# A change to a kernel

A Trainium2 kernel in Tile for eight cores. Each change is traced through the code before it is run; then its result is given, and at the end why.

## The inputs

From the reference program:

~~~python
kernel_name = 'mk_flamingo_gated_d1_seqx_r4_a3a7af'
~~~

The reference program's inputs, by name, type and shape, before any split over the cores:

~~~text
x: bfloat16 [16, 256, 256]
ctx_1024: bfloat16 [16, 256, 256]
g_xattn: bfloat16 [1]
g_ffn: bfloat16 [1]
L0_xattn_wq: bfloat16 [256, 256]
L0_xattn_wk: bfloat16 [256, 256]
L0_xattn_wv: bfloat16 [256, 256]
L0_ffn_Wg: bfloat16 [8, 256]
L0_ffn_W1: bfloat16 [8, 704, 256]
L0_ffn_W2: bfloat16 [8, 704, 256]
L0_ffn_W3: bfloat16 [8, 256, 704]
~~~

## The kernel

This version passes the check below.

~~~python
import concourse.bass as bass
from concourse import mybir
from concourse.dve_ops import TENSOR_MUL_SAT, TENSOR_SCALAR_MUL_SAT
from concourse.libnrt import ArmIdentity, fabric_of
F32 = mybir.dt.float32
BF = mybir.dt.bfloat16
FH = mybir.dt.float16
I32 = mybir.dt.int32
U32 = mybir.dt.uint32
AF = mybir.ActivationFunctionType
ALU = mybir.AluOpType
AX = mybir.AxisListType
ET = mybir.EngineType
GROUPS = [list(range(8))]
BIG = 3.0e38
def input_shard_spec():
    ax = ("core_a", "core_b", "hbm")
    return {
        "x": (ax, None, None),
        "ctx_1024": (ax, None, None),
        "L0_ffn_W1": (ax, None, None),
        "L0_ffn_W2": (ax, None, None),
        "L0_ffn_W3": (ax, None, None),
    }
def chip_arms():
    arms = {}
    for k in range(128):
        a = ArmIdentity(k, n=128)
        arms[a.logical] = a
    return arms
def kernel(tc, ins, outs):
    nc = tc.nc
    x_d, c_d = ins["x"], ins["ctx_1024"]
    w1_d, w2_d, w3_d = ins["L0_ffn_W1"], ins["L0_ffn_W2"], ins["L0_ffn_W3"]
    out_d = outs[0]
    V, A, G, T, SP = nc.vector, nc.scalar, nc.gpsimd, nc.tensor, nc.sync
    arms, fab = chip_arms(), fabric_of(None)
    def root_of(arm):
        t = arms[arm.logical - arm.logical % 8].pa
        return t, fab.reachable_engines(arm.pa.rid, arm.pa.se_id, t.rid, t.se_id)
    with tc.sbuf_pool(name="sb", bufs=1) as sb, tc.psum_pool(name="ps", bufs=1) as pp:
        def tl(name, shape, dt, **kw):
            return sb.tile(shape, dt, name=name, **kw)
        bank = [pp.tile([128, 512], F32, name=f"bank{i}") for i in range(8)]
        def bv(i, dt=F32):
            return bank[i][:] if dt == F32 else bank[i][:].bitcast(dt)
        cyc = [0, 1, 2, 3, 4, 5]
        def nxt():
            i = cyc.pop(0)
            cyc.append(i)
            return i
        with tc.manual_schedule(engines={ET.PE, ET.Activation, ET.DVE, ET.Pool}):
            wc = tl("wc", [128, 11, 256], BF, tag="r3")
            w3 = tl("w3", [128, 2, 704], BF, tag="r0")
            gx = tl("gx", [128, 2], BF)
            wg = tl("wg", [8, 256], BF)
            def warm(n, i=None):
                for _ in range(n):
                    T.matmul(bv(7)[:, 64:512] if i is None else bv(i), lhsT=zz[:, 0:128], rhs=zz[:, 0:448 if i is None else 512], start=True, stop=True)
            wqk = tl("wqk", [128, 3, 2, 256], BF, tag="r2")
            xb = tl("xb", [128, 2, 2, 256], BF)
            cb = tl("cb", [128, 2, 2, 256], BF)
            for i, nm in ((0, "L0_xattn_wq"), (1, "L0_xattn_wk")):
                (SP, A)[i].dma_start(out=wqk[:, i, :, :], in_=ins[nm][:, :].rearrange("(t p) h -> p t h", p=128))
            A.dma_start(out=cb[:].rearrange("p b j d -> p b (j d)"), in_=c_d[:, :, :].rearrange("b (p j) d -> p b (j d)", j=2))
            SP.dma_start(out=wc[:, 1:6, :], in_=w1_d[0, 0:640, :].rearrange("(p j) d -> p j d", j=5))
            A.dma_start(out=xb[:].rearrange("p b j d -> p b (j d)"), in_=x_d[:, :, :].rearrange("b (p j) d -> p b (j d)", j=2))
            SP.dma_start(out=wqk[:, 2, :, :], in_=ins["L0_xattn_wv"][:, :].rearrange("(t p) h -> p t h", p=128))
            SP.dma_start(out=wc[:, 6:11, :], in_=w2_d[0, 0:640, :].rearrange("(p j) d -> p j d", j=5))
            SP.dma_start(out=w3[:], in_=w3_d[0, :, :].rearrange("(t p) h -> p t h", p=128))
            cs, xs = [cb[:, b] for b in range(2)], [xb[:, b] for b in range(2)]
            idb = tl("idb", [128, 128], BF)
            idh = tl("idh", [128, 128], FH)
            ones = tl("ones", [128, 128], BF)
            tri = tl("tri", [128, 128], BF)
            io256 = tl("io256", [128, 256], BF)
            io512 = tl("io512", [128, 512], FH)
            io8 = tl("io8", [128, 8], F32)
            iof = tl("iof", [128, 512], F32, tag="q1")
            zz = tl("zz", [128, 512], BF)
            mh = tl("mh", [128, 4], F32)
            z8 = tl("z8", [128, 8], F32)
            ci = tl("ci", [128, 4], I32)
            wT = tl("wT", [128, 22, 128], BF)
            w3T = tl("w3T", [128, 6, 2, 128], BF)
            WT1 = tl("WT1", [128, 8, 1536], BF)
            WT2 = tl("WT2", [128, 8, 1280], BF)
            W3 = tl("W3", [128, 8, 1536], BF)
            ev = tl("ev", [128, 7, 2, 2, 256], BF)
            V.memset(zz[:], 0.0)
            V.memset(mh[:], -0.5)
            V.memset(z8[:], 0.0)
            for i, v in enumerate((1, 2, 256, 768)):
                V.memset(ci[:, i:i + 1], v)
            dum = tl("dum", [128, 2], F32)
            A.activation(out=dum[:], in_=mh[:, 0:2], func=AF.Tanh)
            G.memset(ones[:], 1.0)
            G.affine_select(out=idb[:], in_=ones[:], compare_op=ALU.is_equal, fill=0.0, base=0,
                            pattern=[[1, 128]], channel_multiplier=-1)
            G.dma_start(out=wg[:], in_=ins["L0_ffn_Wg"][:, :])
            G.dma_start(out=wc[0:64, 0, :], in_=w1_d[0, 640:704, :])
            G.dma_start(out=wc[64:128, 0, :], in_=w2_d[0, 640:704, :])
            G.memset(w3T[64:128, 5, :, :], 0.0)
            G.dma_start(out=gx[:, 0:1], in_=ins["g_xattn"][:].unsqueeze(0).broadcast_to([128, 1]))
            G.dma_start(out=gx[:, 1:2], in_=ins["g_ffn"][:].unsqueeze(0).broadcast_to([128, 1]))
            G.tensor_copy(out=idh[:], in_=idb[:])
            G.affine_select(out=tri[:], in_=ones[:], compare_op=ALU.is_ge, fill=0.0, base=0,
                            pattern=[[1, 128]], channel_multiplier=-1)
            for i in range(6):
                T.matmul(bv(i), lhsT=zz[:, 0:128], rhs=zz[:], start=True, stop=True)
            why = "a group has 256 tokens and 512 pairs"
            _, cr = nc.values_load_multi_w_load_instructions(
                ci[0:1, 0:4], engines=(ET.Activation, ET.DVE, ET.PE), min_val=1, max_val=768, skip_runtime_bounds_check_because=why)
            c1, c2, c256, c768 = cr
            gs = tl("gs", [8, 1], F32)
            wgc = tl("wgc", [8, 256], BF)
            wgf = tl("wgf", [8, 256], F32, tag="io512")
            wgh = tl("wgh", [8, 2, 256], BF)
            wgT = tl("wgT", [128, 2, 2, 8], BF)
            A.activation(out=wgc[:], in_=wg[:], func=AF.Identity, scale=-1.0 / 256, accum_out=gs[:])
            A.activation(out=wgh[:, 0, :], in_=wg[:], func=AF.Identity, bias=gs[:])
            th = tl("th", [128, 2], F32)
            G.tensor_scalar(out=wgf[:], in0=wg[:], scalar1=gs[:], scalar2=None, op0=ALU.add)
            G.tensor_tensor(out=wgh[:, 1, :], in0=wgf[:], in1=wgh[:, 0, :], op=ALU.subtract)
            wcoll = tc.collective(replica_groups=GROUPS, shared_outs=[WT1[:], WT2[:], W3[:]], sems=3, stream="w")
            wcc = wcoll.__enter__()
            def w_tr(blocks, p):
                for i, (t, j) in enumerate(blocks):
                    T.transpose(p[:, i * 128:(i + 1) * 128], wc[:, j, t * 128:(t + 1) * 128], idb[:])
            def w_out(eng, o0, n, p):
                eng(out=wT[:, o0:o0 + n, :].rearrange("p j q -> p (j q)"), in_=p[:, 0:n * 128])
            wqkT = tl("wqkT", [128, 3, 2, 256], BF, tag="r1")
            cx = [tl(f"cx{b}", [128, 2, 2, 2, 128], BF) for b in range(2)]
            def tr_qkv(i, p):
                for ht in range(2):
                    for dt in range(2):
                        T.transpose(p[:, ht * 256 + dt * 128: ht * 256 + dt * 128 + 128],
                                    wqk[:, i, dt, ht * 128:(ht + 1) * 128], idb[:])
            def tr_cx(b, w, p):
                src = (cs[b], xs[b])[w]
                for dt in range(2):
                    for j in range(2):
                        o = ((w * 2 + dt) * 2 + j) * 128
                        T.transpose(p[:, o:o + 128], src[:, j, dt * 128:(dt + 1) * 128], idb[:])
            def cx_out(b, w, p):
                A.copy(out=cx[b][:, w, :, :, :].rearrange("p t j q -> p (t j q)"), in_=p[:, w * 512:w * 512 + 512])
            for i, bk in ((1, 1), (0, 2)):
                tr_qkv(i, bv(bk, BF)[:, 0:512])
                V.tensor_copy(out=wqkT[:, i, :, :].rearrange("p a b -> p (a b)"), in_=bv(bk, BF)[:, 0:512])
            warm(1, 6)
            pm = [bv(m)[:, 0:256] for m in (4, 7)]
            for m in range(2):
                for k in range(2):
                    T.matmul(pm[m], lhsT=wqkT[:, 1, k, m * 128:(m + 1) * 128], rhs=wqkT[:, 0, k, :], start=k == 0, stop=k == 1)
            tr_cx(0, 0, bv(3, BF))
            tr_cx(1, 0, bv(0, BF))
            st = tl("st", [128, 4, 6], F32)
            mv = tl("mv", [128, 4, 2], F32)
            rs = tl("rs", [128, 4], F32)
            ms = tl("ms", [128, 2], F32)
            Mh = tl("Mh", [128, 2, 2, 256], BF, tag="q0")
            def x_stat(*qs):
                for q in qs:
                    V.bn_stats(out=st[:, q, :], in_=xs[q // 2][:, q % 2, :])
            def x_agg(b):
                for q in (b * 2, b * 2 + 1):
                    V.bn_aggr(out=mv[:, q, :], in_=st[:, q, :])
            def x_rs(b):
                r = rs[:, b * 2:b * 2 + 2]
                V.tensor_scalar(out=r, in0=mv[:, b * 2:b * 2 + 2, 1], scalar1=1e-5, scalar2=None, op0=ALU.add)
                G.tensor_tensor(out=r, in0=r, in1=mh[:, 0:2], op=ALU.pow)
            for m in range(2):
                V.tensor_reduce(out=ms[:, m:m + 1], in_=pm[m], axis=AX.X, op=ALU.add)
            V.tensor_scalar(out=ms[:], in0=ms[:], scalar1=-1.0 / 256, scalar2=None, op0=ALU.mult)
            V.tensor_copy(out=cx[0][:, 0, :, :, :].rearrange("p t j q -> p (t j q)"), in_=bv(3, BF)[:, 0:512])
            for m in range(2):
                A.activation(out=Mh[:, 0, m, :], in_=pm[m], func=AF.Identity, bias=ms[:, m:m + 1])
            for m in range(2):
                V.scalar_tensor_tensor(out=Mh[:, 1, m, :], in0=pm[m], scalar=ms[:, m:m + 1],
                                       in1=Mh[:, 0, m, :], op0=ALU.add, op1=ALU.subtract)
            for t in range(2):
                w_tr([(t, j) for j in range(1, 6)], bv(1 + t, BF))
            w_tr([(0, 0), (1, 0)], bv(6, BF)[:, 768:1024])
            w_out(A.copy, 7, 5, bv(2, BF))
            for dt in range(2):
                for j in range(2):
                    T.transpose(bv(5, BF)[:, (dt * 2 + j) * 128:(dt * 2 + j) * 128 + 128], xs[0][:, j, dt * 128:(dt + 1) * 128], idb[:])
            w_out(V.tensor_copy, 2, 5, bv(1, BF))
            V.tensor_copy(out=cx[0][:, 1, :, :, :].rearrange("p t j q -> p (t j q)"), in_=bv(5, BF)[:, 0:512])
            cx_out(1, 0, bv(0, BF))
            w_out(A.copy, 0, 2, bv(6, BF)[:, 768:1024])
            tr_qkv(2, bv(6, BF)[:, 0:512])
            for hl in range(2):
                for dt in range(2):
                    T.transpose(bv(6, BF)[:, 512 + (hl * 2 + dt) * 8:512 + (hl * 2 + dt) * 8 + 8], wgh[:, hl, dt * 128:(dt + 1) * 128], idb[0:8, 0:8])
            x_stat(0, 1)
            winc1 = wcc.remote_dma_broadcast_einops(
                WT1[:], wT[:, 0:12, :].rearrange("p j q -> p (j q)"), remote_sem=wcc.sems[0], repeat="R p f -> S p R f")
            GW = [tl(f"GW{b}", [128, 2, 2, 256], BF) for b in range(2)]
            vv = [tl(f"vv{b}", [128, 2, 256], FH) for b in range(2)]
            Pt = [tl(f"P{b}", [128, 2, 256], FH) for b in range(2)]
            nb = [tl(f"nb{b}", [128, 2], F32) for b in range(2)]
            sm = [tl(f"sm{b}", [128, 2], F32) for b in range(2)]
            wu = tl("wu", [128, 2, 16], BF)
            vw = [tl(f"vw{b}", [128, 2, 2, 8], FH) for b in range(2)]
            pGv = [bv(i).rearrange("p (m d) -> p m d", m=2) for i in (3, 0)]
            pv = [bv(4 + b) for b in range(2)]
            plv = [[bv(1)[:, 0:256], bv(2)[:, 0:256]], [bv(0)[:, 0:256], bv(1)[:, 0:256]]]
            pu = bv(6)[:, 128:144]
            def gw_mm(b):
                for m in range(2):
                    n = 0
                    for hl in range(2):
                        for k in range(2):
                            T.matmul(pGv[b][:, m, :], lhsT=Mh[:, hl, k, m * 128:(m + 1) * 128],
                                     rhs=cx[b][:, 0, k, :, :].rearrange("p j q -> p (j q)"), start=n == 0, stop=n == 3)
                            n += 1
            def gw_hi(b):
                A.copy(out=GW[b][:, 0, :, :], in_=pGv[b])
            def gw_lo(b):
                V.tensor_tensor(out=GW[b][:, 1, :, :], in0=pGv[b], in1=GW[b][:, 0, :, :], op=ALU.subtract)
            def logits(b, hl):
                for j in range(2):
                    for k in range(2):
                        T.matmul(plv[b][j], lhsT=cx[b][:, 1, k, j, :], rhs=GW[b][:, hl, k, :], start=hl + k == 0, stop=hl + k == 2)
            def s_red(b, j):
                V.tensor_reduce(out=nb[b][:, j:j + 1], in_=plv[b][j], axis=AX.X, op=ALU.max)
            def s_exp(b, j):
                V.scalar_tensor_tensor(out=nb[b][:, j:j + 1], in0=nb[b][:, j:j + 1], scalar=-1.0,
                                       in1=rs[:, b * 2 + j:b * 2 + j + 1], op0=ALU.mult, op1=ALU.mult)
                A.activation(out=Pt[b][:, j, :], in_=plv[b][j], func=AF.Exp, bias=nb[b][:, j:j + 1],
                             scale=rs[:, b * 2 + j:b * 2 + j + 1], accum_out=sm[b][:, j:j + 1])
            def vw_evac(b):
                ps = bv(6 + b)
                V.tensor_copy(out=vw[b][:, 0, :, :].rearrange("p j e -> p (j e)"), in_=ps[:, 0:16])
                V.tensor_tensor(out=vw[b][:, 1, :, :].rearrange("p j e -> p (j e)"), in0=ps[:, 0:16],
                                in1=vw[b][:, 0, :, :].rearrange("p j e -> p (j e)"), op=ALU.subtract)
            def pv_mm(b):
                for j in range(2):
                    for k in range(2):
                        T.matmul(pv[b][:, j * 256:(j + 1) * 256], lhsT=cx[b][:, 0, k, j, :], rhs=wqk[:, 2, k, :], start=k == 0, stop=k == 1)
            def vv_out(b):
                A.copy(out=vv[b][:].rearrange("p j d -> p (j d)"), in_=pv[b])
            def vw_mm(b):
                ps = bv(6 + b)
                for j in range(2):
                    n = 0
                    for k in range(2):
                        for hl in range(2):
                            T.matmul(ps[:, j * 8:j * 8 + 8], lhsT=cx[b][:, 0, k, j, :], rhs=wu[:, hl, k * 8:k * 8 + 8], start=n == 0, stop=n == 3)
                            n += 1
            gw_mm(0)
            gw_hi(0)
            A.copy(out=wqkT[:, 2, :, :].rearrange("p a b -> p (a b)"), in_=bv(6, BF)[:, 0:512])
            tr_cx(1, 1, bv(7, BF))
            gw_mm(1)
            gw_hi(1)
            gw_lo(0)
            V.tensor_copy(out=wgT[:].rearrange("p a b c -> p (a b c)"), in_=bv(6, BF)[:, 512:544])
            x_agg(0)
            x_rs(0)
            x_stat(2)
            logits(0, 0)
            logits(0, 1)
            s_red(0, 0)
            s_red(0, 1)
            G.iota(iof[:], pattern=[[1, 512]], base=1, channel_multiplier=0,
                   allow_small_or_imprecise_dtypes=True)
            G.tensor_scalar(out=io8[:], in0=iof[:, 0:8], scalar1=-1.0, scalar2=None, op0=ALU.add)
            G.tensor_copy(out=io256[:], in_=iof[:, 0:256])
            G.tensor_copy(out=io512[:], in_=iof[:])
            cx_out(1, 1, bv(7, BF))
            A.activation(out=th[:], in_=gx[:], func=AF.Tanh)
            s_exp(0, 0)
            s_exp(0, 1)
            for m in range(2):
                n = 0
                for k in range(2):
                    for hl in range(2):
                        T.matmul(pu[:, m * 8:m * 8 + 8], lhsT=wqkT[:, 2, k, m * 128:(m + 1) * 128], rhs=wgT[:, hl, k, :],
                                 start=n == 0, stop=n == 3)
                        n += 1
            V.tensor_copy(out=wu[:, 0, :], in_=pu)
            V.tensor_tensor(out=wu[:, 1, :], in0=pu, in1=wu[:, 0, :], op=ALU.subtract)
            w_tr([(0, j) for j in range(6, 11)], bv(3, BF))
            w_out(A.copy, 12, 5, bv(3, BF))
            pv_mm(0)
            vw_mm(0)
            w_tr([(1, j) for j in range(6, 11)], bv(7, BF))
            gw_lo(1)
            logits(1, 0)
            logits(1, 1)
            w3p, w3q = bv(5, BF), bv(0, BF)[:, 0:512]
            def w3_tr(js):
                for j in js:
                    for dt in range(2):
                        o = (j * 2 + dt) * 128
                        if j < 4:
                            T.transpose(w3p[:, o:o + 128], w3[:, dt, 0:640].rearrange("p (q j) -> p j q", j=5)[:, j, :], idb[:])
                        elif j == 4:
                            T.transpose(w3q[:, o - 1024:o - 896], w3[:, dt, 0:640].rearrange("p (q j) -> p j q", j=5)[:, j, :], idb[:])
                        else:
                            T.transpose(w3q[0:64, o - 1024:o - 896], w3[:, dt, 640:704], idb[:])
            def w3_out(a, n, eng):
                if a < 4:
                    eng(out=w3T[:, a:a + n, :, :].rearrange("p j t q -> p (j t q)"), in_=w3p[:, a * 256:(a + n) * 256])
                else:
                    eng(out=w3T[:, 4, :, :].rearrange("p t q -> p (t q)"), in_=w3q[:, 0:256])
                    eng(out=w3T[0:64, 5, :, :].rearrange("p t q -> p (t q)"), in_=w3q[0:64, 256:512])
            def w3_send():
                wi = wcc.remote_dma_broadcast_einops(
                    W3[:], w3T[:].rearrange("p j t q -> p (j t q)"), remote_sem=wcc.sems[2], repeat="R p f -> S p R f")
                wcc.wait_inc(wcc.sems[0], winc1, acquire=[WT1[:]])
                wcc.wait_inc(wcc.sems[1], winc2, acquire=[WT2[:]])
                wcc.wait_inc(wcc.sems[2], wi, acquire=[W3[:]])
                wcoll.__exit__(None, None, None)
            PT = [tl(f"PT{b}", [128, 2, 2, 128], FH) for b in range(2)]
            x1 = [tl(f"x1_{b}", [128, 2, 256], F32) for b in range(2)]
            xtb = [tl(f"xtb{b}", [128, 2, 256], BF) for b in range(2)]
            S = [tl(f"S{b}", [128, 2, 8, 256], BF) for b in range(2)]
            rank = [tl(f"rank{b}", [128, 24], F32) for b in range(2)]
            oh = [tl(f"oh{b}", [128, 2, 2, 8], BF) for b in range(2)]
            wts = [tl(f"wts{b}", [128, 2, 2], F32) for b in range(2)]
            po_ = [None, None]
            mx8 = [tl(f"mx8{b}", [128, 2, 8], F32) for b in range(2)]
            ix8 = [tl(f"ix8{b}", [128, 2, 8], U32) for b in range(2)]
            msk = [tl(f"msk{b}", [128, 2, 8], BF) for b in range(2)]
            posm = [tl(f"posm{b}", [128, 2, 8], F32) for b in range(2)]
            st2 = [tl(f"st2{b}", [128, 2, 6], F32) for b in range(2)]
            mv2 = [tl(f"mv2{b}", [128, 2, 2], F32) for b in range(2)]
            rs2 = [tl(f"rs2{b}", [128, 2], F32) for b in range(2)]
            nbm = [tl(f"nbm{b}", [128, 2], F32) for b in range(2)]
            nbi = [tl(f"nbi{b}", [128, 2, 8], I32) for b in range(2)]
            bas = [tl(f"bas{b}", [128, 8], F32) for b in range(2)]
            def st_scale(b, j):
                V.reciprocal(out=sm[b][:, j:j + 1], in_=sm[b][:, j:j + 1])
                V.tensor_scalar(out=Pt[b][:, j, :], in0=Pt[b][:, j, :], scalar1=sm[b][:, j:j + 1], scalar2=th[:, 0:1],
                                op0=ALU.mult, op1=ALU.mult)
            pPT = [[bv(2, FH)[:, 0:256], bv(5, FH)[:, 256:512]], [bv(2, FH)[:, 0:256], bv(2, FH)[:, 256:512]]]
            def st_tr(b, j):
                for kt in range(2):
                    T.transpose(pPT[b][j][:, kt * 128:kt * 128 + 128], Pt[b][:, j, kt * 128:(kt + 1) * 128], idh[:])
            def st_pt(b, j, eng):
                eng(out=PT[b][:, j, :, :].rearrange("p a c -> p (a c)"), in_=pPT[b][j])
            def st_pv(b):
                po_[b] = [bv((4, 5)[b])[:, 0:256], bv((3, 5)[b])[:, 256:512]]
                ps = bv(6 + b)
                for j in range(2):
                    o = ps[:, 16 + j * 8:24 + j * 8]
                    n = 0
                    for k in range(2):
                        for hl in range(2):
                            T.matmul(o, lhsT=cx[b][:, 1, k, j, :], rhs=wgT[:, hl, k, :], start=n == 0, stop=False)
                            n += 1
                    for kt in range(2):
                        for hl in range(2):
                            n += 1
                            T.matmul(o, lhsT=PT[b][:, j, kt, :], rhs=vw[b][:, hl, kt, :], start=False, stop=n == 8)
            def st_pvo(b):
                po = po_[b]
                for j in range(2):
                    T.matmul(po[j], lhsT=idb[:], rhs=xs[b][:, j, :], start=True, stop=False)
                    for kt in range(2):
                        T.matmul(po[j], lhsT=PT[b][:, j, kt, :], rhs=vv[b][:, kt, :], start=False, stop=kt == 1)
            def st_top(b):
                ps = bv(6 + b)
                for j in range(2):
                    V.max(out=mx8[b][:, j, :], in_=ps[:, 16 + j * 8:24 + j * 8])
                for j in range(2):
                    V.max_index(out=ix8[b][:, j, :], in_max=mx8[b][:, j, :], in_values=ps[:, 16 + j * 8:24 + j * 8])
            def st_oh(b):
                V.tensor_tensor(out=oh[b][:], in0=io8[:].unsqueeze(1).unsqueeze(1).broadcast_to([128, 2, 2, 8]),
                                in1=ix8[b][:, :, 0:2].unsqueeze(3).broadcast_to([128, 2, 2, 8]), op=ALU.is_equal)
                V.tensor_tensor(out=msk[b][:], in0=oh[b][:, :, 0, :], in1=oh[b][:, :, 1, :], op=ALU.add)
            def st_rank(b):
                ps = bv(6 + b)
                T.matmul(ps[:, 32:40], lhsT=tri[:], rhs=msk[b][:, 0, :], start=True, stop=True)
                T.matmul(ps[:, 40:48], lhsT=tri[:], rhs=msk[b][:, 1, :], start=True, stop=False)
                T.matmul(ps[:, 40:48], lhsT=ones[:], rhs=msk[b][:, 0, :], start=False, stop=True)
                for j in range(2):
                    T.matmul(ps[:, 48:56], lhsT=ones[:], rhs=msk[b][:, j, :], start=j == 0, stop=j == 1)
            def st_stat(b):
                for j in range(2):
                    V.bn_stats(out=st2[b][:, j, :], in_=po_[b][j])
            def st_agg(b):
                for j in range(2):
                    V.bn_aggr(out=mv2[b][:, j, :], in_=st2[b][:, j, :])
                V.tensor_scalar(out=rs2[b][:], in0=mv2[b][:, :, 1], scalar1=1e-5, scalar2=None, op0=ALU.add)
                G.tensor_tensor(out=rs2[b][:], in0=rs2[b][:], in1=mh[:, 0:2], op=ALU.pow)
            def st_pos(b):
                ps = bv(6 + b)
                V.tensor_tensor(out=posm[b][:], in0=ps[:, 32:48].rearrange("p (j e) -> p j e", j=2), in1=msk[b][:], op=ALU.mult)
                V.tensor_scalar(out=nbi[b][:, 0, :], in0=ps[:, 48:56], scalar1=1.0, scalar2=None, op0=ALU.max)
            def st_rcopy(b):
                A.copy(out=rank[b][:], in_=bv(6 + b)[:, 32:56])
            def st_nbm(b):
                V.scalar_tensor_tensor(out=nbm[b][:], in0=mv2[b][:, :, 0], scalar=-1.0, in1=rs2[b][:], op0=ALU.mult, op1=ALU.mult)
            def st_xtb(b, js=(0, 1)):
                for j in js:
                    if b == 1 or j == 0:
                        V.tensor_scalar(out=xtb[b][:, j, :], in0=po_[b][j], scalar1=rs2[b][:, j:j + 1], scalar2=nbm[b][:, j:j + 1],
                                        op0=ALU.mult, op1=ALU.add)
                        continue
                    A.activation(out=xtb[b][:, j, :], in_=po_[b][j], func=AF.Identity, bias=nbm[b][:, j:j + 1], scale=rs2[b][:, j:j + 1])
            def st_x1(b):
                if b == 0:
                    for j in range(2):
                        A.copy(out=x1[b][:, j, :], in_=po_[b][j])
                else:
                    A.copy(out=x1[b][:].rearrange("p j d -> p (j d)"), in_=bv(5))
            def st_bas(b):
                cnt = rank[b][:, 16:24]
                V.tensor_tensor_scan(out=bas[b][:], data0=cnt, data1=z8[:], initial=0.0, op0=ALU.add, op1=ALU.add)
                V.tensor_tensor(out=bas[b][:], in0=bas[b][:], in1=cnt, op=ALU.subtract)
                V.tensor_copy(out=nbi[b][:, 1, :], in_=bas[b][:])
                V.scalar_tensor_tensor(out=wts[b][:], in0=mx8[b][:, :, 0:2], scalar=th[:, 1:2],
                                       in1=rs2[b][:].unsqueeze(2).broadcast_to([128, 2, 2]), op0=ALU.mult, op1=ALU.mult)
            def st_S(b, eng, es):
                for e in es:
                    for j in range(2):
                        eng.tensor_scalar(out=S[b][:, j, e, :], in0=io256[:], scalar1=posm[b][:, j, e:e + 1], scalar2=None, op0=ALU.is_equal)
            def load_regs(b, row, engines, lo, hi):
                r = []
                for i in range(2):
                    _, q = nc.values_load_multi_w_load_instructions(
                        nbi[b][0:1, row, i * 4:i * 4 + 4], engines=engines, min_val=lo, max_val=hi, skip_runtime_bounds_check_because=why)
                    r += list(q)
                return r
            def set_shapes(b, en):
                n = load_regs(b, 0, (en.engine,), 1, 256)
                for i in (0, 4):
                    if en is T:
                        T.move_shape([T.shape_register(b * 8 + i + q) for q in range(4)],
                                     [[(c1, n[i + q]), (c1, c1), (c1, c1), (c1, c1)] for q in range(4)])
                    else:
                        en.move_shape([en.shape_register(b * 16 + i + q) for q in range(4)],
                                      [[(c1, n[i + q]), (c256, c2), (c1, c1), (c1, c1)] for q in range(4)])
                        en.move_shape([en.shape_register(b * 16 + 8 + i + q) for q in range(4)],
                                      [[(c1, n[i + q]), (c768, c2), (c1, c1), (c1, c1)] for q in range(4)])
            hp = [tl(f"h{e}", [128, 6, 3, 256], BF, tag=f"r{e}") for e in range(5)]
            hs = [hp[e // 3][:, :, e % 3, :] for e in range(15)]
            yT = [tl(f"yT{b}", [128, 2, 768], BF, tag=f"GW{b}") for b in range(2)]
            Sw = []
            swT = [tl(f"swT{b}", [128, 4, 2, 128], BF, tag=f"q{b}") for b in range(2)]
            yv = [None, None]
            pos = [tl(f"pos{b}", [128, 2, 2], F32) for b in range(2)]
            tmp = tl("tmp", [128, 2, 2, 8], F32)
            xgs = {}
            def gather(g, e, bk=None, full=False):
                Rn = T.shape_register(g * 8 + e)
                p = bv(nxt() if bk is None else bk).rearrange("p (t n) -> p t n", t=2)
                for dt in range(2):
                    for j in range(2):
                        T.matmul(p[:, dt, :].shape_from_register(Rn), lhsT=xtb[g][:, j, dt * 128:(dt + 1) * 128],
                                 rhs=S[g][:, j, e, :].shape_from_register(Rn), start=j == 0, stop=j == 1)
                xg = tl("xg", [128, 2, 256], BF, tag="xg", bufs=12)
                R = A.shape_register(g * 16 + e)
                if full:
                    A.copy(out=xg[:], in_=p)
                else:
                    A.activation(out=xg[:].shape_from_register(R), in_=p.shape_from_register(R), func=AF.Copy)
                xgs[g, e] = xg
            def ffn_m(g, e, up):
                Rn = T.shape_register(g * 8 + e)
                xg = xgs[g, e]
                h = hs[(g * 8 + e) % 15]
                for pr in range(3):
                    p = bv(nxt()).rearrange("p (q n) -> p q n", q=2)
                    for q in range(2):
                        i = pr * 2 + q
                        for k in range(2):
                            if i == 5:
                                lw = WT1[:, e, k * 128 + 64 * up:k * 128 + 64 * up + 128]
                            elif up:
                                lw = WT2[:, e, (k * 5 + i) * 128:(k * 5 + i + 1) * 128]
                            else:
                                lw = WT1[:, e, (2 + k * 5 + i) * 128:(3 + k * 5 + i) * 128]
                            T.matmul(p[:, q, :].shape_from_register(Rn), lhsT=lw, rhs=xg[:, k, :].shape_from_register(Rn), start=k == 0, stop=k == 1)
                    hv = h[:, pr * 2:pr * 2 + 2, 0:256]
                    if up:
                        R2 = V.shape_register(g * 16 + 8 + e)
                        V.custom_op(TENSOR_MUL_SAT, out=hv.shape_from_register(R2), in0=p.shape_from_register(V.shape_register(g * 16 + e)),
                                    in1=hv.shape_from_register(R2), s0=BIG, s1=-BIG)
                    else:
                        A.activation(out=hv.shape_from_register(A.shape_register(g * 16 + 8 + e)),
                                     in_=p.shape_from_register(A.shape_register(g * 16 + e)), func=AF.Silu)
            def gate(g, e):
                ffn_m(g, e, 0)
            def up(g, e):
                ffn_m(g, e, 1)
            ysem = tc.alloc_semaphore("ysem")
            def ffn_b(g, es, base):
                for e in es:
                    Rn = T.shape_register(g * 8 + e)
                    Wv = W3[:, e, :].rearrange("p (j t q) -> p j t q", t=2, q=128)
                    i = nxt()
                    p = bv(i).rearrange("p (t n) -> p t n", t=2)
                    for dt in range(2):
                        for blk in range(6):
                            T.matmul(p[:, dt, :].shape_from_register(Rn), lhsT=Wv[:, blk, dt, :],
                                     rhs=hs[(g * 8 + e) % 15][:, blk, 0:256].shape_from_register(Rn), start=blk == 0, stop=blk == 5)
                    with tc.tile_critical(name="y_out", done={(ysem, 1): [bank[i], yT[g]]}):
                        V.custom_op(TENSOR_SCALAR_MUL_SAT, out=yT[g][:, :, bass.ds(base[e], 256)].shape_from_register(V.shape_register(g * 16 + 8 + e)),
                                    in0=p.shape_from_register(V.shape_register(g * 16 + e)),
                                    s0=1.0, s1=1.0, imm2=BIG).then_inc(ysem, 1)
            def sw_pos(g):
                t = rank[g][:, 0:16].rearrange("p (j e) -> p j e", j=2)
                G.tensor_tensor(out=t, in0=t, in1=bas[g][:].unsqueeze(1).broadcast_to([128, 2, 8]), op=ALU.add)
                G.tensor_tensor(out=tmp[:], in0=t.unsqueeze(2).broadcast_to([128, 2, 2, 8]), in1=oh[g][:], op=ALU.mult)
                for w in (4, 2):
                    G.tensor_tensor(out=tmp[:, :, :, 0:w], in0=tmp[:, :, :, 0:w], in1=tmp[:, :, :, w:2 * w], op=ALU.add)
                G.tensor_tensor(out=pos[g][:].unsqueeze(3), in0=tmp[:, :, :, 0:1], in1=tmp[:, :, :, 1:2], op=ALU.add)
            def sw_build(g, j):
                if not Sw:
                    t = tl("Sw", [128, 2, 2, 2, 512], BF, tag="S0")
                    Sw.extend(t[:, q] for q in range(2))
                for k in range(2):
                    V.tensor_scalar(out=Sw[g][:, k, j, :], in0=io512[:], scalar1=pos[g][:, j, k:k + 1], scalar2=wts[g][:, j, k:k + 1],
                                    op0=ALU.is_equal, op1=ALU.mult)
                G.tensor_tensor(out=Sw[g][:, 0, j, :], in0=Sw[g][:, 0, j, :], in1=Sw[g][:, 1, j, :], op=ALU.add)
            def sw_tr(g, engs):
                for hf in range(2):
                    p = bv(nxt(), BF)[:, 0:512]
                    for j in range(2):
                        for s in range(2):
                            c = (s * 2 + j) * 128
                            T.transpose(p[:, c:c + 128], Sw[g][:, 0, j, (hf * 2 + s) * 128:(hf * 2 + s + 1) * 128], idb[:])
                    engs[hf](out=swT[g][:, hf * 2:hf * 2 + 2, :, :].rearrange("p a b c -> p (a b c)"), in_=p)
            def y_tr(g):
                yv[g] = tl(f"yv{g}", [128, 4, 256], BF, tag=("cb", "cx0")[g])
                for s in range(4):
                    p = bv(nxt(), BF)[:, 0:256]
                    for dt in range(2):
                        T.transpose(p[:, dt * 128:(dt + 1) * 128], yT[g][:, dt, s * 128:(s + 1) * 128], idb[:])
                    (V.tensor_copy if s % 2 == 0 else A.copy)(out=yv[g][:, s, :], in_=p)
            def combine(g, j):
                po = bv(nxt())[:, 0:256]
                for s in range(4):
                    T.matmul(po, lhsT=swT[g][:, s, j, :], rhs=yv[g][:, s, :], start=s == 0, stop=s == 3)
                res = tl(f"res{g}_{j}", [128, 256], BF, tag=("P0", "P1", "vv0", "vv1")[g * 2 + j])
                V.tensor_tensor(out=res[:], in0=po, in1=x1[g][:, j, :], op=ALU.add)
                return res
            ov = out_d[:, :, :].rearrange("(r b) (p j) d -> b j p r d", b=2, j=2)
            def send(g, pieces):
                res = [combine(g, j) for j in range(2)]
                for arm in tc.SwitchCoreId([ET.Pool], n=128):
                    r = arm.logical % 8
                    if r == 0:
                        cc.wait_entry_barrier(synchronizes=[ev[:]])
                        tot = sum(bin(root_of(arms[arm.logical + q])[1]).count("1") for q in range(1, 8))
                        for j, p0, p1, sem in pieces:
                            cc.wait_inc(cc.sems[sem], tot, acquire=[ev[p0:p1, :, g, j, :]])
                        continue
                    t, m = root_of(arm)
                    for j, p0, p1, sem in pieces:
                        cc.remote_dma(ev[p0:p1, r - 1, g, j, :], res[j][p0:p1, :], remote_sem=cc.sems[sem],
                                      pid=t.pnc, routing_id=t.rid, dma_engine_mask=m)
                for j in range(2):
                    A.dma_start(out=ov[g, j][:, 0, :], in_=res[j][:])
                for j, p0, p1, sem in pieces:
                    SP.dma_start(out=ov[g, j][p0:p1, 1:8], in_=ev[p0:p1, :, g, j, :])
            vv_out(0)
            st_scale(0, 0)
            st_scale(0, 1)
            st_tr(0, 0)
            st_pt(0, 0, A.copy)
            st_tr(0, 1)
            st_pt(0, 1, A.copy)
            vw_evac(0)
            s_red(1, 0)
            s_red(1, 1)
            x_stat(3)
            x_agg(1)
            x_rs(1)
            st_pv(0)
            st_pvo(0)
            pv_mm(1)
            vv_out(1)
            w_out(A.copy, 17, 5, bv(7, BF))
            winc2 = wcc.remote_dma_broadcast_einops(
                WT2[:], wT[:, 12:22, :].rearrange("p j q -> p (j q)"), remote_sem=wcc.sems[1], repeat="R p f -> S p R f")
            st_top(0)
            st_oh(0)
            s_exp(1, 0)
            s_exp(1, 1)
            st_rank(0)
            w3_tr(range(0, 6))
            st_stat(0)
            st_agg(0)
            st_pos(0)
            warm(6, 1)
            st_S(0, V, (0,))
            set_shapes(0, T)
            set_shapes(0, A)
            st_S(0, G, (5,))
            st_nbm(0)
            st_xtb(0)
            A.activation(out=dum[:], in_=th[:], func=AF.Silu)
            gather(0, 0, 1)
            st_S(0, V, (1,))
            w3_out(0, 2, V.tensor_copy)
            w3_out(2, 2, V.tensor_copy)
            w3_out(4, 2, A.copy)
            st_scale(1, 0)
            st_scale(1, 1)
            vw_mm(1)
            st_S(0, V, (2,))
            st_x1(0)
            st_rcopy(0)
            gather(0, 1, 5)
            st_tr(1, 0)
            st_tr(1, 1)
            V.tensor_copy(out=PT[1][:].rearrange("p j a c -> p (j a c)"), in_=bv(2, FH)[:, 0:512])
            vw_evac(1)
            w3_send()
            st_S(0, G, (6,))
            cyc[:] = [0, 6, 4, 3, 1]
            gate(0, 0)
            gather(0, 2)
            gate(0, 1)
            st_pv(1)
            st_S(0, V, (3, 4, 7))
            st_top(1)
            cyc.append(2)
            gather(0, 3)
            st_pvo(1)
            gate(0, 2)
            st_oh(1)
            st_stat(1)
            st_agg(1)
            gate(0, 3)
            st_rank(1)
            gather(0, 4)
            st_pos(1)
            st_rcopy(1)
            cyc.append(7)
            st_bas(0)
            st_nbm(1)
            st_xtb(1)
            gather(0, 5)
            gate(0, 4)
            st_S(1, V, (0, 1))
            st_S(1, G, (3, 4, 5, 6, 7))
            set_shapes(0, V)
            gather(0, 6)
            set_shapes(1, T)
            gate(0, 5)
            st_S(1, V, (2,))
            st_bas(1)
            gather(0, 7)
            set_shapes(1, A)
            gate(0, 6)
            gather(1, 0)
            gate(0, 7)
            up(0, 0)
            gather(1, 1)
            gate(1, 0)
            st_x1(1)
            cyc.append(5)
            up(0, 1)
            sw_pos(0)
            sw_pos(1)
            G.memset(ev[:].rearrange("p a b c d -> p (a b c d)").bitcast(F32), 0.0)
            up(0, 2)
            gate(1, 1)
            gather(1, 2)
            up(0, 3)
            gate(1, 2)
            up(0, 4)
            gather(1, 3)
            up(0, 5)
            set_shapes(1, V)
            gate(1, 3)
            up(0, 6)
            up(0, 7)
            up(1, 0)
            gather(1, 4)
            up(1, 1)
            up(1, 2)
            up(1, 3)
            base = load_regs(0, 1, (ET.DVE,), 0, 512)
            ffn_b(0, (0, 1), base)
            ffn_b(0, (2, 3), base)
            sw_build(0, 0)
            gate(1, 4)
            gather(1, 5)
            ffn_b(0, (4, 5), base)
            sw_build(0, 1)
            gate(1, 5)
            gather(1, 6)
            ffn_b(0, (6, 7), base)
            up(1, 4)
            with tc.collective(replica_groups=GROUPS, shared_outs=[ev[:]], sems=4, stream="o") as cc:
                gate(1, 6)
                gather(1, 7)
                y_tr(0)
                sw_build(1, 0)
                up(1, 5)
                sw_tr(0, (A.copy, A.copy))
                up(1, 6)
                sw_build(1, 1)
                gate(1, 7)
                send(0, ((0, 0, 128, 0), (1, 0, 128, 1)))
                base = load_regs(1, 1, (ET.DVE,), 0, 512)
                up(1, 7)
                ffn_b(1, (0, 1, 2, 3), base)
                sw_tr(1, (A.copy, A.copy))
                ffn_b(1, (4, 5, 6, 7), base)
                warm(2, nxt())
                y_tr(1)
                send(1, ((0, 0, 128, 2), (1, 0, 128, 3)))
~~~

## The check

Each version is built for the chip and then run in the instruction-level simulator with its race detector on. The run must end, and the outputs must be finite and agree with the reference within bounds. A version can fail by a data race, a semaphore race, a deadlock, NaN or inf, wrong values, a read of memory that it has not written, or a refusal by the build. The simulator fills memory that was never written with NaN and refuses most reads of bytes that still belong to an earlier tile. Tile gives a tile its slot at its first write; tiles of one tag take their slots in the order in which the code first writes them, while other ready work may be reordered; a deadlock over slots is found when the kernel is built. The race detector takes semaphore waits and drains, with what follows from them, as order. Queue order serves between TensorE's matmuls and transposes, except in the row-tile case below; on another engine it does not order a compute instruction's write after an earlier compute instruction's read, whatever the distance. It also counts as data races, when nothing orders them, two engines on one PSUM bank and 32-partition quadrant, reads included; two matmuls from different row tiles of one tiling mode into one bank and quadrant; and two Pool instructions in which different Q7 cores both read or both write the same 16 partitions, the cores being counted from each operand's start partition. A wait on an engine's compute instruction covers its earlier compute instructions. Most reads of SBUF or PSUM bytes last written under another tensor's name are refused, padding included.

## Change 1, to the kernel above

~~~diff
--- before.py
+++ after.py
@@ -181,6 +181,10 @@
             for t in range(2):
                 w_tr([(t, j) for j in range(1, 6)], bv(1 + t, BF))
             w_tr([(0, 0), (1, 0)], bv(6, BF)[:, 768:1024])
+            tr_qkv(2, bv(6, BF)[:, 0:512])
+            for hl in range(2):
+                for dt in range(2):
+                    T.transpose(bv(6, BF)[:, 512 + (hl * 2 + dt) * 8:512 + (hl * 2 + dt) * 8 + 8], wgh[:, hl, dt * 128:(dt + 1) * 128], idb[0:8, 0:8])
             w_out(A.copy, 7, 5, bv(2, BF))
             for dt in range(2):
                 for j in range(2):
@@ -189,10 +193,6 @@
             V.tensor_copy(out=cx[0][:, 1, :, :, :].rearrange("p t j q -> p (t j q)"), in_=bv(5, BF)[:, 0:512])
             cx_out(1, 0, bv(0, BF))
             w_out(A.copy, 0, 2, bv(6, BF)[:, 768:1024])
-            tr_qkv(2, bv(6, BF)[:, 0:512])
-            for hl in range(2):
-                for dt in range(2):
-                    T.transpose(bv(6, BF)[:, 512 + (hl * 2 + dt) * 8:512 + (hl * 2 + dt) * 8 + 8], wgh[:, hl, dt * 128:(dt + 1) * 128], idb[0:8, 0:8])
             x_stat(0, 1)
             winc1 = wcc.remote_dma_broadcast_einops(
                 WT1[:], wT[:, 0:12, :].rearrange("p j q -> p (j q)"), remote_sem=wcc.sems[0], repeat="R p f -> S p R f")
@@ -290,7 +290,7 @@
             gw_lo(1)
             logits(1, 0)
             logits(1, 1)
-            w3p, w3q = bv(5, BF), bv(0, BF)[:, 0:512]
+            w3p, w3q = bv(2, BF), bv(0, BF)[:, 0:512]
             def w3_tr(js):
                 for j in js:
                     for dt in range(2):
@@ -567,23 +567,25 @@
             st_tr(0, 1)
             st_pt(0, 1, A.copy)
             vw_evac(0)
-            s_red(1, 0)
-            s_red(1, 1)
             x_stat(3)
             x_agg(1)
             x_rs(1)
+            s_red(1, 0)
+            s_red(1, 1)
             st_pv(0)
+            pv_mm(1)
             st_pvo(0)
-            pv_mm(1)
-            vv_out(1)
             w_out(A.copy, 17, 5, bv(7, BF))
             winc2 = wcc.remote_dma_broadcast_einops(
                 WT2[:], wT[:, 12:22, :].rearrange("p j q -> p (j q)"), remote_sem=wcc.sems[1], repeat="R p f -> S p R f")
             st_top(0)
-            st_oh(0)
             s_exp(1, 0)
             s_exp(1, 1)
+            st_oh(0)
+            A.activation(out=dum[:], in_=th[:], func=AF.Silu)
+            vv_out(1)
             st_rank(0)
+            vw_mm(1)
             w3_tr(range(0, 6))
             st_stat(0)
             st_agg(0)
@@ -595,27 +597,24 @@
             st_S(0, G, (5,))
             st_nbm(0)
             st_xtb(0)
-            A.activation(out=dum[:], in_=th[:], func=AF.Silu)
+            st_x1(0)
             gather(0, 0, 1)
-            st_S(0, V, (1,))
+            st_S(0, V, (1, 2))
+            gather(0, 1, 5)
+            st_scale(1, 0)
+            st_scale(1, 1)
+            st_rcopy(0)
             w3_out(0, 2, V.tensor_copy)
             w3_out(2, 2, V.tensor_copy)
-            w3_out(4, 2, A.copy)
-            st_scale(1, 0)
-            st_scale(1, 1)
-            vw_mm(1)
-            st_S(0, V, (2,))
-            st_x1(0)
-            st_rcopy(0)
-            gather(0, 1, 5)
+            w3_out(4, 2, V.tensor_copy)
+            st_S(0, G, (6,))
+            w3_send()
+            cyc[:] = [0, 6, 4, 3, 1]
+            gate(0, 0)
             st_tr(1, 0)
             st_tr(1, 1)
             V.tensor_copy(out=PT[1][:].rearrange("p j a c -> p (j a c)"), in_=bv(2, FH)[:, 0:512])
             vw_evac(1)
-            w3_send()
-            st_S(0, G, (6,))
-            cyc[:] = [0, 6, 4, 3, 1]
-            gate(0, 0)
             gather(0, 2)
             gate(0, 1)
             st_pv(1)
~~~

### Trace

1. The hunks in order.
 - Hunks 1 and 2: `tr_qkv(2, ...)` and the `wgh` transposes into bank 6 move ahead of three weight copies and the bank-5 transposes.
 - Hunk 3: `w3p` goes from bank 5 to bank 2.
 - Hunk 4: `s_red(1,*)` moves behind `x_rs(1)`, `pv_mm(1)` (bank 5) ahead of `st_pvo(0)`, and `st_oh(0)`, the Silu warm-up on `dum`, `vv_out(1)` and `vw_mm(1)` (bank 7) to new places.
 - Hunk 5: `st_x1(0)`, `gather(0,1,5)`, `st_scale(1,*)` and Pool's `st_S(0,G,(6,))` move. `w3_out(4,...)` goes from ScalarE to VectorE. `st_tr(1,*)`, the `PT[1]` copy and `vw_evac(1)` go behind `gate(0,0)`.

2. Bank 6 in hunk 1. `w_tr([(0,0),(1,0)])` fills bf16 columns 768 to 1023, `tr_qkv` 0 to 511, the `wgh` transposes 512 to 543. Does one overwrite another before its reader? The ranges are disjoint. A transpose clears status bits, not data, as the Trainium skill's PSUM page states, and no accumulation is open there. `w_out(A.copy, 0, 2, ...)` now follows all the PE writes; same-bank pairs of two engines are serialized by bank, so it waits for the last.

3. Sources of the moved transposes: `wqk[:,2]` comes by an SP DMA, `wgh` from ScalarE and Pool lines much earlier. None waits for later PE work, so PE stalls at most. `winc1` still follows all three `w_out` calls filling `wT[0:12]`.

4. Does `w3p` in bank 2 meet live data? The last earlier users are `plv[0][1]`, read by `s_exp(0,1)`, and `pPT[0][0]`, read by `st_pt(0, 0, A.copy)`. Both reads precede `w3_tr`. For j=0 the columns are 0 to 255, for j=3 they end at 1023: 2048 bytes, exactly one bank. j=4 and 5 go to bank 0, whose `plv[1][0]` is read by `s_exp(1,0)` earlier.

5. Bank 2 is also `pPT[1]`. Do `st_tr(1,0)` and `st_tr(1,1)` erase w3 before it is copied? `w3_out(0, 2, ...)` and `w3_out(2, 2, ...)` now stand before them and read columns 0 to 1023. The `PT[1]` copy then reads the new 512 FH columns, and only afterwards does `cyc.append(2)` release the bank to the rotation.

6. Bank 5: `st_pt(0,1)` reads it, then `pv_mm(1)` writes it, then `vv_out(1)` reads it, and `gather(0, 1, 5)` writes only after that. The gather's ScalarE read precedes `st_pvo(1)`. `po_[0]` lies in banks 4 and 3, so `pv_mm(1)` before `st_pvo(0)` touches none of it. `vv[1]` is ready before `st_pvo(1)`.

7. Bank 7: `w_out(A.copy,17,5,...)` reads it before `vw_mm(1)` writes columns 0 to 15. Does anything clear them before the later `vw_evac(1)`? `warm(6, 1)` goes to bank 1, `gate(0,0)` takes 0, 6 and 4, and 7 enters `cyc` later. `st_pv(1)` comes after the evacuation.

8. `gate(0,0)` overwrites banks 0, 6 and 4. Bank 0 is read by `w3_out(4,...)`, bank 6 by `st_pos(0)` and `st_rcopy(0)`, bank 4 by `st_xtb(0)` and `st_x1(0)`; all stand earlier. `gather(0,2)` takes bank 3 and `gate(0,1)` takes 1, 0, 6, as the rotation did before.

9. Operands: VectorE reading bf16 PSUM into SBUF is legal. `w3T[64:128,5]` is still Pool's memset. `gather(0,1,5)` has `S` column 1 from `st_S(0, V, (1, 2))`, and shapes from `set_shapes(0,T)` and `(0,A)` before it; `gather(0,2)` has column 2.

10. Could the later PT work deadlock behind the gate? The gate needs `WT1`, acquired in `w3_send`, which needs `winc1`, `winc2` and the w3 send. Their producers, among them `w3_tr` and three VectorE copies, come before the gate on every core. Pool's `st_S(0,G,(6,))` needs only `posm[0]` and `io256`. No cycle forms. Tags r0 and `xg` keep their first-write order; `w3`'s last reader precedes `h0`.

11. Small orders: `rs[1]` is made before `s_exp(1)`; `s_red` needs only the logits. The Silu warm-up follows the last Exp, reads `th` and has no reader of `dum`. `st_oh(0)` follows `st_top(0)` and precedes `st_rank(0)`. The VectorE `PT[1]` and `vw[1]` writes are first writes, so no same-engine write after read is added.

12. The riskiest access is bank 2 shared by w3 and `pPT[1]`; the two `w3_out` calls ahead of `st_tr(1, 0)` close it. The forecast is a pass, with residual doubt over bank conflicts.

Verdict before the run: it passes the check (chance of passing: 88 in 100).

### Result

The version passed the check.

## Why change 1 passed

A near version failed with a data race:

~~~text
concourse.bass_interp.WorkerRaceCondition: Worker process crashed during simulation: 1 (exit code 1), 2 (exit code 1), 3 (exit code 1), 4 (exit code 1), 5 (exit code 1), 6 (exit code 1), 7 (exit code 1), 8 (exit code 1)
Worker 1 raised bass_rust.RaceCondition: Multi-core race on WT1_139: prior op issued by core 0, current op issued by core 0 (detected on core 0)
READ(WT1_139) without proper synchronization with prior op WRITE(WT1_139) that updates collective_0_88 to 2, but this READ only waited on collective_0_88 >= 0.
[cut]
~~~

From that version to this one:

~~~diff
--- before.py
+++ after.py
@@ -609,4 +609,5 @@
             w3_out(4, 2, V.tensor_copy)
             st_S(0, G, (6,))
+            w3_send()
             cyc[:] = [0, 6, 4, 3, 1]
             gate(0, 0)
@@ -615,5 +616,4 @@
             V.tensor_copy(out=PT[1][:].rearrange("p j a c -> p (j a c)"), in_=bv(2, FH)[:, 0:512])
             vw_evac(1)
-            w3_send()
             gather(0, 2)
             gate(0, 1)
~~~

The change could most easily have broken at the first read of the gathered weights. `gate(0, 0)` runs matmuls whose `lhsT` is `WT1[:, e, ...]`, and the bytes of `WT1` arrive by the broadcast recorded in `winc1`.

The line that keeps this right is `wcc.wait_inc(wcc.sems[0], winc1, acquire=[WT1[:]])` inside `w3_send`. It holds no engine; it makes later reads of `WT1` on this core wait for the announced count. A read written before the call gets no such wait. The passing version calls `w3_send()` ahead of `cyc[:] = [0, 6, 4, 3, 1]` and `gate(0, 0)`, while the `PT[1]` work moves behind the gate.

The near version left `w3_send()` after `vw_evac(1)`, so the gate stood before the declaration. Its message fits this: a READ of `WT1_139` against a WRITE that updates `collective_0_88` to 2, where the read "only waited on collective_0_88 >= 0". The 2 is what one sender adds to a receiver. The reading instruction is not named; by the code it is a matmul of `gate(0, 0)`, the only `WT1` reader between the two positions.

The rule is from the tools' settled facts and the message.

On a chip. No chip run of this version is shown, and a pass in the simulator leaves that open.

The trace in hindsight. The forecast was right. Step 10 came nearest to the deciding point: the gate needs `WT1`, "acquired in `w3_send`". It used this to exclude a deadlock and never asked whether the call stands before the first read; step 12 named bank 2 as riskiest, while the near run broke at `WT1`.

Step 10 miscounts: "three VectorE copies" are three `w3_out` calls but four copies, since `w3_out(4, 2, V.tensor_copy)` copies twice. It also ties the gate to too much: the `wait_inc` calls here hold no engine, so the gate's reads of `WT1` wait only for the count of `winc1`, not for `winc2` or the w3 send. Its conclusion that no cycle forms stands. Step 11 holds: the hi and lo halves of `vw[1]` are disjoint bytes, each written for the first time; that lo reads hi on VectorE is a read after write, not a write after read.

The pass settles the bank conflict doubt of step 12 for the simulator.

To carry over. When work is moved around the first consumer of a collective's destination, check that the `wait_inc` with that buffer in `acquire=` is still written before the first read, since it orders only later accesses.
